# Last-quarter tail rebuilt as four row/hidden pieces with bias matmuls, plus a PE warm-up and a rotated quarter loop on TensorE

A Trainium2 kernel in raw Bass, reviewed for correctness before it was run.

## The reference

~~~python
import numpy as np
import jax
import jax.numpy as jnp
def _softmax(x, axis=-1):
    return jax.nn.softmax(x, axis=axis)
def _gelu(x):
    return jax.nn.gelu(x, approximate=True)
def _silu(x):
    return jax.nn.silu(x)
def _sigmoid(x):
    return jax.nn.sigmoid(x)
def _layernorm(x, axis=-1, eps=1e-05):
    m = jnp.mean(x, axis=axis, keepdims=True)
    v = jnp.var(x, axis=axis, keepdims=True)
    return (x - m) / jnp.sqrt(v + eps)
def _scatter_add(tgt, idx, src, axis=0):
    return tgt.at[idx].add(src)
def _segment_sum(src, seg, n):
    return jax.ops.segment_sum(src, seg, n)
kernel_name = 'mk_rec_standalone_d1_rec_r8_aebe8f'
def setup_inputs(seed: int=0):
    np.random.seed(seed)
    _w = jnp.asarray
    def _rec_inputs():
        import jax
        import jax.numpy as jnp
        _rk = jax.random.key(seed)
        r_w_features = jax.random.uniform(jax.random.fold_in(_rk, 1), (1024, 5120), jnp.float32, 0.0, 1)
        r_b_features = jax.random.uniform(jax.random.fold_in(_rk, 2), (1024, 5120), jnp.float32, 0.0, 1)
        r_white_to_move = jax.random.uniform(jax.random.fold_in(_rk, 3), (1024, 1), jnp.float32, 0.0, 0.999707)
        return (r_w_features, r_b_features, r_white_to_move)
    r_w_features, r_b_features, r_white_to_move = _rec_inputs()
    def _L0_rec_setup():
        import jax, jax.numpy as jnp
        import numpy as np
        INPUT_LAYER_SIZE = 5120
        L1, L2, L3 = (256, 32, 32)
        key = jax.random.key(seed)
        ks = jax.random.split(key, 12)
        B = 512
        w_features = jax.random.uniform(ks[0], (B, INPUT_LAYER_SIZE), dtype=jnp.float32)
        b_features = jax.random.uniform(ks[1], (B, INPUT_LAYER_SIZE), dtype=jnp.float32)
        white_to_move = jax.random.uniform(ks[2], (B, 1), dtype=jnp.float32)
        s_in = 1.0 / np.sqrt(INPUT_LAYER_SIZE)
        s1 = 1.0 / np.sqrt(2 * L1)
        s2 = 1.0 / np.sqrt(L2)
        s3 = 1.0 / np.sqrt(L3)
        W_in = jax.random.uniform(ks[3], (L1, INPUT_LAYER_SIZE), jnp.float32, -s_in, s_in)
        b_in = jax.random.uniform(ks[4], (L1,), jnp.float32, -s_in, s_in)
        W1 = jax.random.uniform(ks[5], (L2, 2 * L1), jnp.float32, -s1, s1)
        b1 = jax.random.uniform(ks[6], (L2,), jnp.float32, -s1, s1)
        W2 = jax.random.uniform(ks[7], (L3, L2), jnp.float32, -s2, s2)
        b2 = jax.random.uniform(ks[8], (L3,), jnp.float32, -s2, s2)
        W3 = jax.random.uniform(ks[9], (1, L3), jnp.float32, -s3, s3)
        b3 = jax.random.uniform(ks[10], (1,), jnp.float32, -s3, s3)
        return {'w_features': w_features, 'b_features': b_features, 'white_to_move': white_to_move, 'W_in': W_in, 'b_in': b_in, 'W1': W1, 'b1': b1, 'W2': W2, 'b2': b2, 'W3': W3, 'b3': b3}
    _L0_rec_all = _L0_rec_setup()
    _L0_rec_in = {k: v for k, v in _L0_rec_all.items() if k in ('W_in', 'b_in', 'W1', 'b1', 'W2', 'b2', 'W3', 'b3')}
    del _L0_rec_all
    return {'r_w_features': r_w_features, 'r_b_features': r_b_features, 'r_white_to_move': r_white_to_move, 'L0_rec_W_in': _L0_rec_in['W_in'], 'L0_rec_b_in': _L0_rec_in['b_in'], 'L0_rec_W1': _L0_rec_in['W1'], 'L0_rec_b1': _L0_rec_in['b1'], 'L0_rec_W2': _L0_rec_in['W2'], 'L0_rec_b2': _L0_rec_in['b2'], 'L0_rec_W3': _L0_rec_in['W3'], 'L0_rec_b3': _L0_rec_in['b3']}
def reference(r_w_features, r_b_features, r_white_to_move, L0_rec_W_in, L0_rec_b_in, L0_rec_W1, L0_rec_b1, L0_rec_W2, L0_rec_b2, L0_rec_W3, L0_rec_b3):
    import jax
    import jax.numpy as jnp
    def _L0_rec_ref(w_features, b_features, white_to_move, W_in, b_in, W1, b1, W2, b2, W3, b3):
        import jax, jax.numpy as jnp
        import numpy as np
        INPUT_LAYER_SIZE = 5120
        L1, L2, L3 = (256, 32, 32)
        white = w_features @ W_in.T + b_in
        black = b_features @ W_in.T + b_in
        wb = jnp.concatenate([white, black], axis=1)
        bw = jnp.concatenate([black, white], axis=1)
        accum = white_to_move * wb + (1.0 - white_to_move) * bw
        h1 = jnp.clip(accum, 0.0, 1.0)
        h2 = jnp.clip(h1 @ W1.T + b1, 0.0, 1.0)
        h3 = jnp.clip(h2 @ W2.T + b2, 0.0, 1.0)
        return h3 @ W3.T + b3
    y = _L0_rec_ref(r_w_features, r_b_features, r_white_to_move, L0_rec_W_in, L0_rec_b_in, L0_rec_W1, L0_rec_b1, L0_rec_W2, L0_rec_b2, L0_rec_W3, L0_rec_b3)
    return y
_drawn_inputs = setup_inputs
def setup_inputs(seed=0):
    import zlib
    import numpy as np
    out = dict(_drawn_inputs(seed))
    spreads = {}
    factors = {}
    for name, (base, spread) in spreads.items():
        noise = np.random.default_rng([zlib.crc32(name.encode()), seed]).standard_normal(out[name].shape)
        drawn = base * np.exp(spread * noise) if base else spread * noise
        out[name] = jnp.asarray(drawn.astype(out[name].dtype))
    for name, factor in factors.items():
        out[name] = (out[name] * factor).astype(out[name].dtype)
    return out
~~~

## The kernel before

This version passed the check below.

~~~python
import numpy as np
import concourse.bass as bass
import concourse.mybir as mybir
from concourse.alu_op_type import AluOpType as ALU
ROWS = 1024
FEATURES = 5120
HIDDEN = 256
NARROW = 32
P = 128
K_TILES = FEATURES // P
M_TILES = HIDDEN // P
QUARTERS = 4
Q_ROWS = ROWS // QUARTERS
COLS = 2 * Q_ROWS
GROUP = 2
GROUPS = K_TILES // GROUP
SLOTS = 4
TURNS = GROUPS // SLOTS
ALL_TURNS = TURNS * QUARTERS
MLP_CHUNKS = 2 * HIDDEN // P
LAYER1_AFTER, LAYER2_AFTER, LAYER3_AFTER = 7, 12, 16
MIX_AFTER, RECTIFY_AFTER = 3, 5
BLOCKS = P // NARROW
B_ROWS = Q_ROWS // BLOCKS
W1_AT = 0
B_IN_AT = W1_AT + MLP_CHUNKS * NARROW
B1_AT = B_IN_AT + M_TILES
B2_AT = B1_AT + 1
B3_AT = B2_AT + 1
W2_AT = B3_AT + 1
W3_AT = W2_AT + P
SMALL_COLS = W3_AT + BLOCKS
def nnue_program(nc, features, w_in, white_to_move, small, out):
    f32, f32r = mybir.dt.float32, mybir.dt.float32r
    ACT = mybir.ActivationFunctionType
    from contextlib import ExitStack
    with ExitStack() as ctx:
        def sb(name, shape, dt=f32):
            return ctx.enter_context(nc.sbuf_tensor(name, shape, dt))
        def sem(name):
            return ctx.enter_context(nc.semaphore(name))
        w_hi = sb("w_hi", [P, K_TILES * HIDDEN], f32r)
        w_lo = sb("w_lo", [P, K_TILES * HIDDEN], f32r)
        w_raw = sb("w_raw", [P, SLOTS, GROUP * HIDDEN])
        x_raw = sb("x_raw", [P, SLOTS, GROUP * COLS])
        x_hi = sb("x_hi", [P, SLOTS, GROUP * COLS], f32r)
        x_lo = sb("x_lo", [P, SLOTS, GROUP * COLS], f32r)
        params = sb("params", [P, SMALL_COLS])
        side = sb("side", [P, ROWS])
        colours = sb("colours", [P, M_TILES, COLS])
        swing = sb("swing", [P, M_TILES, Q_ROWS])
        mixed = sb("mixed", [P, M_TILES, 2, Q_ROWS])
        rect = sb("rect", [P, M_TILES, 2, Q_ROWS])
        h1_hi = sb("h1_hi", [P, M_TILES, 2, Q_ROWS], f32r)
        h1_lo = sb("h1_lo", [P, M_TILES, 2, Q_ROWS], f32r)
        w1_parts = sb("w1_parts", [P, MLP_CHUNKS, P], f32r)
        low1 = sb("low1", [NARROW, Q_ROWS])
        pre2 = sb("pre2", [NARROW, Q_ROWS])
        h2 = sb("h2", [P, B_ROWS])
        rect3 = sb("rect3", [P, B_ROWS])
        h3 = sb("h3", [P, B_ROWS])
        scores = sb("scores", [BLOCKS, QUARTERS * B_ROWS])
        acc = ctx.enter_context(nc.psum_tensor("acc", [P, 2 * QUARTERS, 512], f32))
        layer1 = acc[:, 0, 0:Q_ROWS]
        layer2 = acc[:, 0, Q_ROWS:Q_ROWS + B_ROWS]
        layer3 = acc[0:BLOCKS, 1, 0:B_ROWS]
        params_in = sem("params_in")
        side_in = sem("side_in")
        w_in_slot = [sem(f"w_in_slot{s}") for s in range(SLOTS)]
        x_in_slot = [sem(f"x_in_slot{s}") for s in range(SLOTS)]
        first_w_in = sem("first_w_in")
        first_x_in = sem("first_x_in")
        w_hi_ready = sem("w_hi_ready")
        w_lo_ready = sem("w_lo_ready")
        x_hi_ready = sem("x_hi_ready")
        x_lo_ready = sem("x_lo_ready")
        x_used = sem("x_used")
        first_acc_ready = sem("first_acc_ready")
        colours_ready = sem("colours_ready")
        mix_step = sem("mix_step")
        rect_ready = sem("rect_ready")
        h1_hi_ready = sem("h1_hi_ready")
        h1_ready = sem("h1_ready")
        w1_zero = sem("w1_zero")
        w1_hi_ready = sem("w1_hi_ready")
        w1_ready = sem("w1_ready")
        layer1_ready = sem("layer1_ready")
        low1_ready = sem("low1_ready")
        pre2_ready = sem("pre2_ready")
        h2_ready = sem("h2_ready")
        layer2_ready = sem("layer2_ready")
        rect3_ready = sem("rect3_ready")
        h3_ready = sem("h3_ready")
        layer3_ready = sem("layer3_ready")
        scores_ready = sem("scores_ready")
        out_done = sem("out_done")
        MIX_STEPS = 4
        mixed_steps = lambda q, m: MIX_STEPS * (M_TILES * q + m)
        block = ctx.enter_context(nc.Block())
        @block.sync
        def _(sp):
            def load_w(group, s):
                sp.dma_start(w_raw[:, s, :], w_in[:, bass.ds(group * (GROUP * HIDDEN), GROUP * HIDDEN)]
                             ).then_inc(w_in_slot[s], 16)
            def load_x(group, s):
                sp.dma_start(x_raw[:, s, :], features[bass.ds(group, 1), :, :].rearrange("a p n -> (a p) n")
                             ).then_inc(x_in_slot[s], 16)
            sp.dma_start(x_raw[:, 0, 0:COLS], features[0, :, 0:COLS]).then_inc(first_x_in, 16)
            sp.dma_start(x_raw[:, 0, COLS:], features[0, :, COLS:]).then_inc(x_in_slot[0], 16)
            for s in range(1, SLOTS):
                load_w(s, s)
                load_x(s, s)
            with sp.Fori(1, TURNS) as turn:
                for s in range(SLOTS):
                    sp.wait_ge(w_lo_ready, ((turn - 1) * SLOTS + s + 1) * GROUP)
                    load_w(turn * SLOTS + s, s)
                    sp.wait_ge(x_lo_ready, ((turn - 1) * SLOTS + s + 1) * GROUP)
                    load_x(turn * SLOTS + s, s)
            with sp.Fori(TURNS, ALL_TURNS) as turn:
                for s in range(SLOTS):
                    sp.wait_ge(x_lo_ready, ((turn - 1) * SLOTS + s + 1) * GROUP)
                    load_x(turn * SLOTS + s, s)
            sp.wait_ge(scores_ready, QUARTERS)
            sp.dma_start(out.rearrange("a (q b r) -> (a b) q r", q=QUARTERS, b=BLOCKS),
                         scores[:, :].rearrange("b (q r) -> b q r", q=QUARTERS)).then_inc(out_done, 16)
            sp.wait_ge(out_done, 16)
        @block.gpsimd
        def _(pool):
            pool.dma_start(params[:, :], small).then_inc(params_in, 16)
            pool.dma_start(side[:, :], white_to_move.to_broadcast([P, ROWS])).then_inc(side_in, 16)
            nc.gpsimd.memset(w1_parts[:, :, 2 * NARROW:].bitcast(f32), 0.0).then_inc(w1_zero, 1)
        @block.scalar
        def _(act):
            def split_w(turn, s, group):
                act.wait_ge(w_in_slot[s], 16 * (turn + 1))
                nc.scalar.activation(w_hi[:, bass.ds(group * (GROUP * HIDDEN), GROUP * HIDDEN)],
                                     w_raw[:, s, :], ACT.Copy).then_inc(w_hi_ready, GROUP)
            def split_x(turn, s, group, first=False):
                act.wait_ge(x_in_slot[s], 16 * (turn + 1))
                if not first:
                    act.wait_ge(x_used, group - SLOTS + 1)
                nc.scalar.activation(x_hi[:, s, :], x_raw[:, s, :], ACT.Copy).then_inc(x_hi_ready, GROUP)
            def evacuate(q, m):
                if m < M_TILES - 1:
                    act.wait_ge(first_acc_ready, q + 1)
                else:
                    act.wait_ge(x_used, GROUPS * (q + 1))
                nc.scalar.activation(colours[:, m, :], acc[:, bass.ds(2 * q + m, 1), :]
                                     .rearrange("p a n -> p (a n)"), ACT.Identity,
                                     bias=params[:, B_IN_AT + m:B_IN_AT + m + 1]
                                     ).then_inc(colours_ready, 1)
            def rectify(q, m):
                act.wait_ge(mix_step, mixed_steps(q, m) + MIX_STEPS)
                nc.scalar.activation(rect[:, m, :, :], mixed[:, m, :, :], ACT.Relu
                                     ).then_inc(rect_ready, 1)
            def rectify3(q):
                act.wait_ge(layer2_ready, q + 1)
                nc.scalar.activation(rect3[:, :], layer2, ACT.Relu,
                                     bias=params[:, B2_AT:B2_AT + 1]).then_inc(rect3_ready, 1)
            def write_scores(q):
                act.wait_ge(layer3_ready, q + 1)
                nc.scalar.activation(scores[:, bass.ds(q * B_ROWS, B_ROWS)], layer3, ACT.Identity,
                                     bias=params[0:BLOCKS, B3_AT:B3_AT + 1]).then_inc(scores_ready, 1)
            act.dma_start(w_raw[:, 0, 0:HIDDEN], w_in[:, 0:HIDDEN]).then_inc(first_w_in, 16)
            act.dma_start(w_raw[:, 0, HIDDEN:], w_in[:, HIDDEN:GROUP * HIDDEN]).then_inc(w_in_slot[0], 16)
            for k, (w_in_sem, x_in_sem) in enumerate([(first_w_in, first_x_in),
                                                      (w_in_slot[0], x_in_slot[0])]):
                act.wait_ge(w_in_sem, 16)
                nc.scalar.activation(w_hi[:, k * HIDDEN:(k + 1) * HIDDEN],
                                     w_raw[:, 0, k * HIDDEN:(k + 1) * HIDDEN], ACT.Copy
                                     ).then_inc(w_hi_ready, 1)
                act.wait_ge(x_in_sem, 16)
                nc.scalar.activation(x_hi[:, 0, k * COLS:(k + 1) * COLS],
                                     x_raw[:, 0, k * COLS:(k + 1) * COLS], ACT.Copy
                                     ).then_inc(x_hi_ready, 1)
            for s in range(1, SLOTS):
                split_w(0, s, s)
                split_x(0, s, s, first=True)
            with act.Fori(1, TURNS) as turn:
                for s in range(SLOTS):
                    split_w(turn, s, turn * SLOTS + s)
                    split_x(turn, s, turn * SLOTS + s)
            act.wait_ge(params_in, 16)
            nc.scalar.activation(w1_parts[:, :, 0:NARROW], params[:, W1_AT:B_IN_AT].rearrange(
                "p (c n) -> p c n", c=MLP_CHUNKS), ACT.Copy).then_inc(w1_hi_ready, 1)
            with act.Fori(1, QUARTERS) as q:
                for g in range(GROUPS):
                    split_x(q * TURNS + g // SLOTS, g % SLOTS, q * GROUPS + g)
                    if g == MIX_AFTER:
                        for m in range(M_TILES):
                            evacuate(q - 1, m)
                    if g == RECTIFY_AFTER:
                        for m in range(M_TILES):
                            rectify(q - 1, m)
                    if g == LAYER2_AFTER + SLOTS - 1:
                        rectify3(q - 1)
                    if g == LAYER3_AFTER + SLOTS - 1:
                        write_scores(q - 1)
            evacuate(QUARTERS - 1, 0)
            rectify(QUARTERS - 1, 0)
            evacuate(QUARTERS - 1, 1)
            rectify(QUARTERS - 1, 1)
            rectify3(QUARTERS - 1)
            write_scores(QUARTERS - 1)
        @block.vector
        def _(dve):
            def split_w(group, s):
                dve.wait_ge(w_hi_ready, (group + 1) * GROUP)
                cols = bass.ds(group * (GROUP * HIDDEN), GROUP * HIDDEN)
                nc.vector.tensor_tensor(w_lo[:, cols], w_raw[:, s, :], w_hi[:, cols].bitcast(f32),
                                        ALU.subtract).then_inc(w_lo_ready, GROUP)
            def split_x(group, s):
                dve.wait_ge(x_hi_ready, (group + 1) * GROUP)
                nc.vector.tensor_tensor(x_lo[:, s, :], x_raw[:, s, :], x_hi[:, s, :].bitcast(f32),
                                        ALU.subtract).then_inc(x_lo_ready, GROUP)
            def mix(q, m):
                white = colours[:, m, 0:Q_ROWS]
                black = colours[:, m, Q_ROWS:2 * Q_ROWS]
                done = mixed_steps(q, m)
                dve.wait_ge(colours_ready, M_TILES * q + m + 1)
                nc.vector.tensor_tensor(swing[:, m, :], white, black, ALU.subtract
                                        ).then_inc(mix_step, 1)
                dve.wait_ge(mix_step, done + 1)
                nc.vector.tensor_tensor(swing[:, m, :], swing[:, m, :],
                                        side[:, bass.ds(q * Q_ROWS, Q_ROWS)], ALU.mult
                                        ).then_inc(mix_step, 1)
                dve.wait_ge(mix_step, done + 2)
                nc.vector.tensor_tensor(mixed[:, m, 0, :], black, swing[:, m, :], ALU.add
                                        ).then_inc(mix_step, 1)
                nc.vector.tensor_tensor(mixed[:, m, 1, :], white, swing[:, m, :], ALU.subtract
                                        ).then_inc(mix_step, 1)
            def clip1(q, m):
                dve.wait_ge(mix_step, mixed_steps(q, m) + MIX_STEPS)
                nc.vector.tensor_scalar(h1_hi[:, m, :, :], mixed[:, m, :, :], 0.0, 1.0, ALU.max, ALU.min
                                        ).then_inc(h1_hi_ready, 1)
                dve.wait_ge(h1_hi_ready, M_TILES * q + m + 1)
                dve.wait_ge(rect_ready, M_TILES * q + m + 1)
                nc.vector.scalar_tensor_tensor(h1_lo[:, m, :, :], rect[:, m, :, :], 1.0,
                                               h1_hi[:, m, :, :].bitcast(f32), ALU.min, ALU.subtract
                                               ).then_inc(h1_ready, 1)
            def clip2(q):
                dve.wait_ge(layer1_ready, q + 1)
                nc.vector.tensor_copy(low1[:, :], layer1[NARROW:2 * NARROW, :]).then_inc(low1_ready, 1)
                dve.wait_ge(low1_ready, q + 1)
                nc.vector.scalar_tensor_tensor(pre2[:, :], layer1[0:NARROW, :],
                                               params[0:NARROW, B1_AT:B1_AT + 1], low1[:, :],
                                               ALU.add, ALU.add).then_inc(pre2_ready, 1)
                dve.wait_ge(pre2_ready, q + 1)
                for b in range(BLOCKS):
                    last = nc.vector.tensor_scalar(h2[b * NARROW:(b + 1) * NARROW, :],
                                                   pre2[:, b * B_ROWS:(b + 1) * B_ROWS],
                                                   0.0, 1.0, ALU.max, ALU.min)
                last.then_inc(h2_ready, 1)
            def cap3(q):
                dve.wait_ge(rect3_ready, q + 1)
                nc.vector.tensor_scalar(h3[:, :], rect3[:, :], 1.0, None, ALU.min).then_inc(h3_ready, 1)
            for k in range(GROUP):
                w_cols, x_cols = (slice(k * n, (k + 1) * n) for n in (HIDDEN, COLS))
                dve.wait_ge(w_hi_ready, k + 1)
                nc.vector.tensor_tensor(w_lo[:, w_cols], w_raw[:, 0, w_cols],
                                        w_hi[:, w_cols].bitcast(f32), ALU.subtract).then_inc(w_lo_ready, 1)
                dve.wait_ge(x_hi_ready, k + 1)
                nc.vector.tensor_tensor(x_lo[:, 0, x_cols], x_raw[:, 0, x_cols],
                                        x_hi[:, 0, x_cols].bitcast(f32), ALU.subtract
                                        ).then_inc(x_lo_ready, 1)
            for s in range(1, SLOTS):
                split_w(s, s)
                split_x(s, s)
            with dve.Fori(1, TURNS) as turn:
                for s in range(SLOTS):
                    split_w(turn * SLOTS + s, s)
                    split_x(turn * SLOTS + s, s)
            dve.wait_ge(side_in, 16)
            dve.wait_ge(w1_hi_ready, 1)
            w1 = params[:, W1_AT:B_IN_AT].rearrange("p (c n) -> p c n", c=MLP_CHUNKS)
            nc.vector.tensor_tensor(w1_parts[:, :, NARROW:2 * NARROW], w1,
                                    w1_parts[:, :, 0:NARROW].bitcast(f32), ALU.subtract
                                    ).then_inc(w1_ready, 1)
            with dve.Fori(1, QUARTERS) as q:
                for g in range(GROUPS):
                    split_x(q * GROUPS + g, g % SLOTS)
                    if g == MIX_AFTER:
                        for m in range(M_TILES):
                            mix(q - 1, m)
                    if g == RECTIFY_AFTER:
                        for m in range(M_TILES):
                            clip1(q - 1, m)
                    if g == LAYER1_AFTER + SLOTS - 1:
                        clip2(q - 1)
                    if g == LAYER3_AFTER + SLOTS - 2:
                        cap3(q - 1)
            for m in range(M_TILES):
                mix(QUARTERS - 1, m)
                clip1(QUARTERS - 1, m)
            clip2(QUARTERS - 1)
            cap3(QUARTERS - 1)
        @block.tensor
        def _(pe):
            def bank(q, m):
                return acc[:, bass.ds(2 * q + m, 1), :].rearrange("p a n -> p (a n)")
            def parts(g, k, m):
                at = (g * GROUP + k) * HIDDEN + m * P
                cols = slice(k * COLS, (k + 1) * COLS)
                return (w_hi[:, at:at + P], w_lo[:, at:at + P],
                        x_hi[:, g % SLOTS, cols], x_lo[:, g % SLOTS, cols])
            def first_group():
                for k in range(GROUP):
                    pe.wait_ge(w_hi_ready, k + 1)
                    pe.wait_ge(x_hi_ready, k + 1)
                    for m in range(M_TILES):
                        wh, wl, xh, xl = parts(0, k, m)
                        nc.tensor.matmul(bank(0, m), wh, xh, start=k == 0, stop=False)
                    pe.wait_ge(w_lo_ready, k + 1)
                    for m in range(M_TILES):
                        wh, wl, xh, xl = parts(0, k, m)
                        nc.tensor.matmul(bank(0, m), wl, xh, start=False, stop=False)
                    pe.wait_ge(x_lo_ready, k + 1)
                    for m in range(M_TILES):
                        wh, wl, xh, xl = parts(0, k, m)
                        last = nc.tensor.matmul(bank(0, m), wh, xl, start=False, stop=False)
                last.then_inc(x_used, 1)
            def multiply(q, groups, first_quarter=False):
                done = groups[-1] + 1
                if first_quarter:
                    pe.wait_ge(w_hi_ready, done * GROUP)
                    pe.wait_ge(w_lo_ready, done * GROUP)
                pe.wait_ge(x_hi_ready, (q * GROUPS + done) * GROUP)
                pe.wait_ge(x_lo_ready, (q * GROUPS + done) * GROUP)
                for m in range(M_TILES):
                    for g in groups:
                        for k in range(GROUP):
                            wh, wl, xh, xl = parts(g, k, m)
                            opens, closes = g == 0 and k == 0, g == GROUPS - 1 and k == GROUP - 1
                            nc.tensor.matmul(bank(q, m), wh, xh, start=opens, stop=False)
                            nc.tensor.matmul(bank(q, m), wh, xl, start=False, stop=False)
                            last = nc.tensor.matmul(bank(q, m), wl, xh, start=False, stop=closes)
                    if done == GROUPS and m < M_TILES - 1:
                        last.then_inc(first_acc_ready, 1)
                last.then_inc(x_used, len(groups))
            def small_layer1(q, m):
                pe.wait_ge(h1_ready, M_TILES * q + m + 1)
                for half in range(2):
                    for part in (h1_hi, h1_lo):
                        opens = m == 0 and half == 0 and part is h1_hi
                        closes = m == M_TILES - 1 and half == 1 and part is h1_lo
                        last = nc.tensor.matmul(layer1, w1_parts[:, half * M_TILES + m, :],
                                                part[:, m, half, :], start=opens, stop=closes)
                if m == M_TILES - 1:
                    last.then_inc(layer1_ready, 1)
            def small_layer2(q):
                pe.wait_ge(h2_ready, q + 1)
                nc.tensor.matmul(layer2, params[:, W2_AT:W2_AT + P], h2[:, :],
                                 start=True, stop=True).then_inc(layer2_ready, 1)
            def small_layer3(q):
                pe.wait_ge(h3_ready, q + 1)
                nc.tensor.matmul(layer3, params[:, W3_AT:W3_AT + BLOCKS], h3[:, :],
                                 start=True, stop=True).then_inc(layer3_ready, 1)
            first_group()
            for g in range(1, GROUPS - 2):
                multiply(0, [g], first_quarter=True)
            multiply(0, [GROUPS - 2, GROUPS - 1], first_quarter=True)
            pe.wait_ge(w1_zero, 1)
            pe.wait_ge(w1_ready, 1)
            with pe.Fori(1, QUARTERS) as q:
                for g in range(GROUPS - 2):
                    multiply(q, [g])
                    if g == LAYER1_AFTER:
                        for m in range(M_TILES):
                            small_layer1(q - 1, m)
                    if g == LAYER2_AFTER:
                        small_layer2(q - 1)
                    if g == LAYER3_AFTER:
                        small_layer3(q - 1)
                multiply(q, [GROUPS - 2, GROUPS - 1])
            for m in range(M_TILES):
                small_layer1(QUARTERS - 1, m)
            small_layer2(QUARTERS - 1)
            small_layer3(QUARTERS - 1)
def _lay_out(r_w_features, r_b_features, r_white_to_move, W_in, b_in, W1, b1, W2, b2, W3, b3):
    def stream(x):
        return np.asarray(x).reshape(QUARTERS, Q_ROWS, GROUPS, GROUP, P).transpose(0, 2, 4, 3, 1)
    features = np.stack([stream(r_w_features), stream(r_b_features)], axis=4)
    features = np.ascontiguousarray(features).reshape(QUARTERS * GROUPS, P, GROUP * COLS)
    w_in = np.ascontiguousarray(np.asarray(W_in).reshape(HIDDEN, K_TILES, P).transpose(2, 1, 0))
    small = np.zeros((P, SMALL_COLS), np.float32)
    small[:, W1_AT:B_IN_AT] = np.asarray(W1).reshape(NARROW, MLP_CHUNKS, P).transpose(2, 1, 0).reshape(P, -1)
    small[:, B_IN_AT:B1_AT] = np.asarray(b_in).reshape(M_TILES, P).T
    small[:NARROW, B1_AT] = np.asarray(b1)
    for b in range(BLOCKS):
        rows = slice(b * NARROW, (b + 1) * NARROW)
        small[rows, B2_AT] = np.asarray(b2)
        small[b, B3_AT] = np.asarray(b3)[0]
        small[rows, W2_AT + b * NARROW:W2_AT + (b + 1) * NARROW] = np.asarray(W2).T
        small[rows, W3_AT + b] = np.asarray(W3)[0]
    return {
        "features": features,
        "w_in": w_in.reshape(P, K_TILES * HIDDEN),
        "white_to_move": np.ascontiguousarray(r_white_to_move).reshape(1, ROWS),
        "small": small,
    }
def kernel(r_w_features, r_b_features, r_white_to_move, L0_rec_W_in, L0_rec_b_in, L0_rec_W1, L0_rec_b1,
           L0_rec_W2, L0_rec_b2, L0_rec_W3, L0_rec_b3):
    import concourse.bacc as bacc
    from concourse.bass_utils import run_bass_kernel_spmd
    arrays = _lay_out(r_w_features, r_b_features, r_white_to_move, L0_rec_W_in, L0_rec_b_in, L0_rec_W1,
                      L0_rec_b1, L0_rec_W2, L0_rec_b2, L0_rec_W3, L0_rec_b3)
    nc = bacc.Bacc("TRN2", target_bir_lowering=False, num_devices=1)
    args = [nc.dram_tensor(f"{n}_dram", a.shape, mybir.dt.float32, kind="ExternalInput").ap()
            for n, a in arrays.items()]
    out = nc.dram_tensor("scores_dram", (1, ROWS), mybir.dt.float32, kind="ExternalOutput").ap()
    nnue_program(nc, *args, out)
    result = run_bass_kernel_spmd(nc, [{f"{n}_dram": a for n, a in arrays.items()}], core_ids=[0])
    return result.results[0]["scores_dram"].reshape(ROWS, 1)
~~~

## The change

The change shortens the tail after the last feature group. The final four groups of quarter 3 are held in the four slots and multiplied as four (hidden tile, row half) pieces. ScalarE evacuation, the VectorE colour mix and the first narrow layer of one piece can then run under the matmuls of the next. In that tail, biases enter PSUM through one-row matmuls opened early, and layer 1 runs in plain fp32 into 32-column tiles, so each layer needs a single clip. Eight zero matmuls warm the PE while the first loads arrive, and the quarter loop is rotated so that only the last four groups of quarter 3 are left after it.

~~~diff
--- before.py
+++ after.py
@@ -17,20 +17,27 @@
 SLOTS = 4
 TURNS = GROUPS // SLOTS
 ALL_TURNS = TURNS * QUARTERS
 MLP_CHUNKS = 2 * HIDDEN // P
-LAYER1_AFTER, LAYER2_AFTER, LAYER3_AFTER = 7, 12, 16
+LAYER1_AFTER, LAYER2_AFTER, LAYER3_AFTER = 7, 12, 15
 MIX_AFTER, RECTIFY_AFTER = 3, 5
 BLOCKS = P // NARROW
 B_ROWS = Q_ROWS // BLOCKS
+HALVES = 2
+H_ROWS = Q_ROWS // HALVES
+PIECES = [(m, h) for m in range(M_TILES) for h in range(HALVES)]
+WARM_UP = 8
 W1_AT = 0
 B_IN_AT = W1_AT + MLP_CHUNKS * NARROW
 B1_AT = B_IN_AT + M_TILES
 B2_AT = B1_AT + 1
 B3_AT = B2_AT + 1
 W2_AT = B3_AT + 1
 W3_AT = W2_AT + P
-SMALL_COLS = W3_AT + BLOCKS
+B1_ROW_AT = W3_AT + BLOCKS
+B2_ROW_AT = B1_ROW_AT + P
+B3_ROW_AT = B2_ROW_AT + P
+SMALL_COLS = B3_ROW_AT + BLOCKS
 def nnue_program(nc, features, w_in, white_to_move, small, out):
     f32, f32r = mybir.dt.float32, mybir.dt.float32r
     ACT = mybir.ActivationFunctionType
     from contextlib import ExitStack
@@ -46,9 +53,9 @@
         x_hi = sb("x_hi", [P, SLOTS, GROUP * COLS], f32r)
         x_lo = sb("x_lo", [P, SLOTS, GROUP * COLS], f32r)
         params = sb("params", [P, SMALL_COLS])
         side = sb("side", [P, ROWS])
-        colours = sb("colours", [P, M_TILES, COLS])
+        colours = sb("colours", [P, M_TILES, 2, Q_ROWS])
         swing = sb("swing", [P, M_TILES, Q_ROWS])
         mixed = sb("mixed", [P, M_TILES, 2, Q_ROWS])
         rect = sb("rect", [P, M_TILES, 2, Q_ROWS])
         h1_hi = sb("h1_hi", [P, M_TILES, 2, Q_ROWS], f32r)
@@ -58,13 +65,19 @@
         pre2 = sb("pre2", [NARROW, Q_ROWS])
         h2 = sb("h2", [P, B_ROWS])
         rect3 = sb("rect3", [P, B_ROWS])
         h3 = sb("h3", [P, B_ROWS])
+        ones = sb("ones", [1, B_ROWS])
+        zeros = sb("zeros", [P, 512], mybir.dt.bfloat16)
         scores = sb("scores", [BLOCKS, QUARTERS * B_ROWS])
         acc = ctx.enter_context(nc.psum_tensor("acc", [P, 2 * QUARTERS, 512], f32))
         layer1 = acc[:, 0, 0:Q_ROWS]
         layer2 = acc[:, 0, Q_ROWS:Q_ROWS + B_ROWS]
         layer3 = acc[0:BLOCKS, 1, 0:B_ROWS]
+        last1 = acc[:, 2, 0:B_ROWS]
+        last2 = acc[:, 3, 0:B_ROWS]
+        last3 = acc[0:BLOCKS, 4, 0:B_ROWS]
+        warm_out = acc[:, 2 * QUARTERS - 1, :]
         params_in = sem("params_in")
         side_in = sem("side_in")
         w_in_slot = [sem(f"w_in_slot{s}") for s in range(SLOTS)]
         x_in_slot = [sem(f"x_in_slot{s}") for s in range(SLOTS)]
@@ -74,9 +87,10 @@
         w_lo_ready = sem("w_lo_ready")
         x_hi_ready = sem("x_hi_ready")
         x_lo_ready = sem("x_lo_ready")
         x_used = sem("x_used")
-        first_acc_ready = sem("first_acc_ready")
+        zeros_ready = sem("zeros_ready")
+        ones_ready = sem("ones_ready")
         colours_ready = sem("colours_ready")
         mix_step = sem("mix_step")
         rect_ready = sem("rect_ready")
         h1_hi_ready = sem("h1_hi_ready")
@@ -92,8 +106,18 @@
         rect3_ready = sem("rect3_ready")
         h3_ready = sem("h3_ready")
         layer3_ready = sem("layer3_ready")
         scores_ready = sem("scores_ready")
+        piece_acc_ready = sem("piece_acc_ready")
+        piece_out = sem("piece_out")
+        piece_step = sem("piece_step")
+        last1_ready = sem("last1_ready")
+        last_h2_ready = sem("last_h2_ready")
+        last2_ready = sem("last2_ready")
+        last_h3_ready = sem("last_h3_ready")
+        last3_ready = sem("last3_ready")
+        last_scores_ready = sem("last_scores_ready")
+        PIECE_STEPS = 5
         out_done = sem("out_done")
         MIX_STEPS = 4
         mixed_steps = lambda q, m: MIX_STEPS * (M_TILES * q + m)
         block = ctx.enter_context(nc.Block())
@@ -119,16 +143,18 @@
             with sp.Fori(TURNS, ALL_TURNS) as turn:
                 for s in range(SLOTS):
                     sp.wait_ge(x_lo_ready, ((turn - 1) * SLOTS + s + 1) * GROUP)
                     load_x(turn * SLOTS + s, s)
-            sp.wait_ge(scores_ready, QUARTERS)
+            sp.wait_ge(scores_ready, QUARTERS - 1)
+            sp.wait_ge(last_scores_ready, 1)
             sp.dma_start(out.rearrange("a (q b r) -> (a b) q r", q=QUARTERS, b=BLOCKS),
                          scores[:, :].rearrange("b (q r) -> b q r", q=QUARTERS)).then_inc(out_done, 16)
             sp.wait_ge(out_done, 16)
         @block.gpsimd
         def _(pool):
             pool.dma_start(params[:, :], small).then_inc(params_in, 16)
             pool.dma_start(side[:, :], white_to_move.to_broadcast([P, ROWS])).then_inc(side_in, 16)
+            nc.gpsimd.memset(ones[:, :], 1.0).then_inc(ones_ready, 1)
             nc.gpsimd.memset(w1_parts[:, :, 2 * NARROW:].bitcast(f32), 0.0).then_inc(w1_zero, 1)
         @block.scalar
         def _(act):
             def split_w(turn, s, group):
@@ -140,14 +166,11 @@
                 if not first:
                     act.wait_ge(x_used, group - SLOTS + 1)
                 nc.scalar.activation(x_hi[:, s, :], x_raw[:, s, :], ACT.Copy).then_inc(x_hi_ready, GROUP)
             def evacuate(q, m):
-                if m < M_TILES - 1:
-                    act.wait_ge(first_acc_ready, q + 1)
-                else:
-                    act.wait_ge(x_used, GROUPS * (q + 1))
-                nc.scalar.activation(colours[:, m, :], acc[:, bass.ds(2 * q + m, 1), :]
-                                     .rearrange("p a n -> p (a n)"), ACT.Identity,
+                act.wait_ge(x_used, GROUPS * (q + 1))
+                nc.scalar.activation(colours[:, m, :, :], acc[:, bass.ds(2 * q + m, 1), :]
+                                     .rearrange("p a (c n) -> p (a c) n", c=2), ACT.Identity,
                                      bias=params[:, B_IN_AT + m:B_IN_AT + m + 1]
                                      ).then_inc(colours_ready, 1)
             def rectify(q, m):
                 act.wait_ge(mix_step, mixed_steps(q, m) + MIX_STEPS)
@@ -193,16 +216,18 @@
                         for m in range(M_TILES):
                             rectify(q - 1, m)
                     if g == LAYER2_AFTER + SLOTS - 1:
                         rectify3(q - 1)
-                    if g == LAYER3_AFTER + SLOTS - 1:
+                    if g == GROUPS - 1:
                         write_scores(q - 1)
-            evacuate(QUARTERS - 1, 0)
-            rectify(QUARTERS - 1, 0)
-            evacuate(QUARTERS - 1, 1)
-            rectify(QUARTERS - 1, 1)
-            rectify3(QUARTERS - 1)
-            write_scores(QUARTERS - 1)
+            for n, (m, h) in enumerate(PIECES):
+                rows = slice(h * H_ROWS, (h + 1) * H_ROWS)
+                act.wait_ge(piece_acc_ready, n + 1)
+                nc.scalar.activation(colours[:, m, :, rows],
+                                     acc[:, 2 * (QUARTERS - 1) + m, :]
+                                     .rearrange("p (c n) -> p c n", c=2)[:, :, rows], ACT.Identity,
+                                     bias=params[:, B_IN_AT + m:B_IN_AT + m + 1]
+                                     ).then_inc(piece_out, 1)
         @block.vector
         def _(dve):
             def split_w(group, s):
                 dve.wait_ge(w_hi_ready, (group + 1) * GROUP)
@@ -213,10 +238,9 @@
                 dve.wait_ge(x_hi_ready, (group + 1) * GROUP)
                 nc.vector.tensor_tensor(x_lo[:, s, :], x_raw[:, s, :], x_hi[:, s, :].bitcast(f32),
                                         ALU.subtract).then_inc(x_lo_ready, GROUP)
             def mix(q, m):
-                white = colours[:, m, 0:Q_ROWS]
-                black = colours[:, m, Q_ROWS:2 * Q_ROWS]
+                white, black = colours[:, m, 0, :], colours[:, m, 1, :]
                 done = mixed_steps(q, m)
                 dve.wait_ge(colours_ready, M_TILES * q + m + 1)
                 nc.vector.tensor_tensor(swing[:, m, :], white, black, ALU.subtract
                                         ).then_inc(mix_step, 1)
@@ -253,8 +277,27 @@
                 last.then_inc(h2_ready, 1)
             def cap3(q):
                 dve.wait_ge(rect3_ready, q + 1)
                 nc.vector.tensor_scalar(h3[:, :], rect3[:, :], 1.0, None, ALU.min).then_inc(h3_ready, 1)
+            def mix_piece(n, m, h):
+                rows = slice(h * H_ROWS, (h + 1) * H_ROWS)
+                white, black = colours[:, m, 0, rows], colours[:, m, 1, rows]
+                turn = swing[:, m, rows]
+                done = PIECE_STEPS * n
+                dve.wait_ge(piece_out, n + 1)
+                nc.vector.tensor_tensor(turn, white, black, ALU.subtract).then_inc(piece_step, 1)
+                dve.wait_ge(piece_step, done + 1)
+                last_q = (QUARTERS - 1) * Q_ROWS
+                nc.vector.tensor_tensor(turn, turn, side[:, last_q + h * H_ROWS:last_q + (h + 1) * H_ROWS],
+                                        ALU.mult).then_inc(piece_step, 1)
+                dve.wait_ge(piece_step, done + 2)
+                nc.vector.tensor_tensor(mixed[:, m, 0, rows], black, turn, ALU.add).then_inc(piece_step, 1)
+                nc.vector.tensor_tensor(mixed[:, m, 1, rows], white, turn, ALU.subtract
+                                        ).then_inc(piece_step, 1)
+                dve.wait_ge(piece_step, done + 4)
+                nc.vector.tensor_scalar(mixed[:, m, :, rows], mixed[:, m, :, rows], 0.0, 1.0,
+                                        ALU.max, ALU.min).then_inc(piece_step, 1)
+            nc.vector.memset(zeros[:, :], 0.0).then_inc(zeros_ready, 1)
             for k in range(GROUP):
                 w_cols, x_cols = (slice(k * n, (k + 1) * n) for n in (HIDDEN, COLS))
                 dve.wait_ge(w_hi_ready, k + 1)
                 nc.vector.tensor_tensor(w_lo[:, w_cols], w_raw[:, 0, w_cols],
@@ -288,13 +331,16 @@
                     if g == LAYER1_AFTER + SLOTS - 1:
                         clip2(q - 1)
                     if g == LAYER3_AFTER + SLOTS - 2:
                         cap3(q - 1)
-            for m in range(M_TILES):
-                mix(QUARTERS - 1, m)
-                clip1(QUARTERS - 1, m)
-            clip2(QUARTERS - 1)
-            cap3(QUARTERS - 1)
+            for n, (m, h) in enumerate(PIECES):
+                mix_piece(n, m, h)
+            dve.wait_ge(last1_ready, 1)
+            nc.vector.tensor_scalar(h2[:, :], last1, 0.0, 1.0, ALU.max, ALU.min).then_inc(last_h2_ready, 1)
+            dve.wait_ge(last2_ready, 1)
+            nc.vector.tensor_scalar(h3[:, :], last2, 0.0, 1.0, ALU.max, ALU.min).then_inc(last_h3_ready, 1)
+            dve.wait_ge(last3_ready, 1)
+            nc.vector.tensor_copy(scores[:, (QUARTERS - 1) * B_ROWS:], last3).then_inc(last_scores_ready, 1)
         @block.tensor
         def _(pe):
             def bank(q, m):
                 return acc[:, bass.ds(2 * q + m, 1), :].rearrange("p a n -> p (a n)")
@@ -318,26 +364,46 @@
                     for m in range(M_TILES):
                         wh, wl, xh, xl = parts(0, k, m)
                         last = nc.tensor.matmul(bank(0, m), wh, xl, start=False, stop=False)
                 last.then_inc(x_used, 1)
-            def multiply(q, groups, first_quarter=False):
-                done = groups[-1] + 1
+            def multiply(q, g, first_quarter=False):
                 if first_quarter:
-                    pe.wait_ge(w_hi_ready, done * GROUP)
-                    pe.wait_ge(w_lo_ready, done * GROUP)
-                pe.wait_ge(x_hi_ready, (q * GROUPS + done) * GROUP)
-                pe.wait_ge(x_lo_ready, (q * GROUPS + done) * GROUP)
+                    pe.wait_ge(w_hi_ready, (g + 1) * GROUP)
+                    pe.wait_ge(w_lo_ready, (g + 1) * GROUP)
+                pe.wait_ge(x_hi_ready, (q * GROUPS + g + 1) * GROUP)
+                pe.wait_ge(x_lo_ready, (q * GROUPS + g + 1) * GROUP)
                 for m in range(M_TILES):
-                    for g in groups:
-                        for k in range(GROUP):
-                            wh, wl, xh, xl = parts(g, k, m)
-                            opens, closes = g == 0 and k == 0, g == GROUPS - 1 and k == GROUP - 1
-                            nc.tensor.matmul(bank(q, m), wh, xh, start=opens, stop=False)
-                            nc.tensor.matmul(bank(q, m), wh, xl, start=False, stop=False)
-                            last = nc.tensor.matmul(bank(q, m), wl, xh, start=False, stop=closes)
-                    if done == GROUPS and m < M_TILES - 1:
-                        last.then_inc(first_acc_ready, 1)
-                last.then_inc(x_used, len(groups))
+                    for k in range(GROUP):
+                        wh, wl, xh, xl = parts(g, k, m)
+                        opens, closes = g == 0 and k == 0, g == GROUPS - 1 and k == GROUP - 1
+                        nc.tensor.matmul(bank(q, m), wh, xh, start=opens, stop=False)
+                        nc.tensor.matmul(bank(q, m), wh, xl, start=False, stop=False)
+                        last = nc.tensor.matmul(bank(q, m), wl, xh, start=False, stop=closes)
+                last.then_inc(x_used, 1)
+            def multiply_piece(m, h):
+                rows = slice(h * H_ROWS, (h + 1) * H_ROWS)
+                out_piece = acc[:, 2 * (QUARTERS - 1) + m, :].rearrange("p (c n) -> p c n", c=2)[:, :, rows]
+                for g in range(GROUPS - SLOTS, GROUPS):
+                    for k in range(GROUP):
+                        wh, wl, xh, xl = parts(g, k, m)
+                        xh, xl = (x.rearrange("p (c n) -> p c n", c=2)[:, :, rows] for x in (xh, xl))
+                        nc.tensor.matmul(out_piece, wh, xh, start=False, stop=False)
+                        nc.tensor.matmul(out_piece, wh, xl, start=False, stop=False)
+                        last = nc.tensor.matmul(out_piece, wl, xh, start=False,
+                                                stop=h == HALVES - 1 and g == GROUPS - 1 and k == GROUP - 1)
+                last.then_inc(piece_acc_ready, 1)
+            def last_layer1(n, m, h):
+                pe.wait_ge(piece_step, PIECE_STEPS * (n + 1))
+                for half in range(2):
+                    c = half * M_TILES + m
+                    for b in range(h * BLOCKS // HALVES, (h + 1) * BLOCKS // HALVES):
+                        last = nc.tensor.matmul(
+                            last1[b * NARROW:(b + 1) * NARROW, :],
+                            params[:, W1_AT + c * NARROW:W1_AT + (c + 1) * NARROW],
+                            mixed[:, m, half, b * B_ROWS:(b + 1) * B_ROWS],
+                            start=False, stop=m == M_TILES - 1 and half == 1, tile_position=(0, b * NARROW))
+                if n == len(PIECES) - 1:
+                    last.then_inc(last1_ready, 1)
             def small_layer1(q, m):
                 pe.wait_ge(h1_ready, M_TILES * q + m + 1)
                 for half in range(2):
                     for part in (h1_hi, h1_lo):
@@ -354,29 +420,46 @@
             def small_layer3(q):
                 pe.wait_ge(h3_ready, q + 1)
                 nc.tensor.matmul(layer3, params[:, W3_AT:W3_AT + BLOCKS], h3[:, :],
                                  start=True, stop=True).then_inc(layer3_ready, 1)
+            pe.wait_ge(zeros_ready, 1)
+            for _ in range(WARM_UP):
+                nc.tensor.matmul(warm_out, zeros[:, 0:P], zeros[:, :], start=True, stop=True)
             first_group()
-            for g in range(1, GROUPS - 2):
-                multiply(0, [g], first_quarter=True)
-            multiply(0, [GROUPS - 2, GROUPS - 1], first_quarter=True)
-            pe.wait_ge(w1_zero, 1)
-            pe.wait_ge(w1_ready, 1)
+            for g in range(1, GROUPS - SLOTS):
+                multiply(0, g, first_quarter=True)
             with pe.Fori(1, QUARTERS) as q:
-                for g in range(GROUPS - 2):
-                    multiply(q, [g])
+                pe.wait_ge(w_hi_ready, K_TILES)
+                pe.wait_ge(w_lo_ready, K_TILES)
+                for g in range(GROUPS - SLOTS, GROUPS):
+                    multiply(q - 1, g)
+                for g in range(GROUPS - SLOTS):
+                    multiply(q, g)
                     if g == LAYER1_AFTER:
+                        pe.wait_ge(w1_zero, 1)
+                        pe.wait_ge(w1_ready, 1)
                         for m in range(M_TILES):
                             small_layer1(q - 1, m)
                     if g == LAYER2_AFTER:
                         small_layer2(q - 1)
                     if g == LAYER3_AFTER:
                         small_layer3(q - 1)
-                multiply(q, [GROUPS - 2, GROUPS - 1])
-            for m in range(M_TILES):
-                small_layer1(QUARTERS - 1, m)
-            small_layer2(QUARTERS - 1)
-            small_layer3(QUARTERS - 1)
+            pe.wait_ge(ones_ready, 1)
+            for to, at, width in ((last1, B1_ROW_AT, P), (last2, B2_ROW_AT, P), (last3, B3_ROW_AT, BLOCKS)):
+                nc.tensor.matmul(to, params[0:1, at:at + width], ones[:, :], start=True, stop=False)
+            pe.wait_ge(x_hi_ready, QUARTERS * K_TILES)
+            pe.wait_ge(x_lo_ready, QUARTERS * K_TILES)
+            for n, (m, h) in enumerate(PIECES):
+                multiply_piece(m, h)
+                if n >= 1:
+                    last_layer1(n - 1, *PIECES[n - 1])
+            last_layer1(len(PIECES) - 1, *PIECES[-1])
+            pe.wait_ge(last_h2_ready, 1)
+            nc.tensor.matmul(last2, params[:, W2_AT:W2_AT + P], h2[:, :],
+                             start=False, stop=True).then_inc(last2_ready, 1)
+            pe.wait_ge(last_h3_ready, 1)
+            nc.tensor.matmul(last3, params[:, W3_AT:W3_AT + BLOCKS], h3[:, :],
+                             start=False, stop=True).then_inc(last3_ready, 1)
 def _lay_out(r_w_features, r_b_features, r_white_to_move, W_in, b_in, W1, b1, W2, b2, W3, b3):
     def stream(x):
         return np.asarray(x).reshape(QUARTERS, Q_ROWS, GROUPS, GROUP, P).transpose(0, 2, 4, 3, 1)
     features = np.stack([stream(r_w_features), stream(r_b_features)], axis=4)
@@ -385,8 +468,11 @@
     small = np.zeros((P, SMALL_COLS), np.float32)
     small[:, W1_AT:B_IN_AT] = np.asarray(W1).reshape(NARROW, MLP_CHUNKS, P).transpose(2, 1, 0).reshape(P, -1)
     small[:, B_IN_AT:B1_AT] = np.asarray(b_in).reshape(M_TILES, P).T
     small[:NARROW, B1_AT] = np.asarray(b1)
+    small[0, B1_ROW_AT:B2_ROW_AT] = np.tile(np.asarray(b1), BLOCKS)
+    small[0, B2_ROW_AT:B3_ROW_AT] = np.tile(np.asarray(b2), BLOCKS)
+    small[0, B3_ROW_AT:] = np.asarray(b3)[0]
     for b in range(BLOCKS):
         rows = slice(b * NARROW, (b + 1) * NARROW)
         small[rows, B2_AT] = np.asarray(b2)
         small[b, B3_AT] = np.asarray(b3)[0]
~~~

## The check

The check is the build for the chip, then a run in the instruction-level simulator with its race detector on. The run must end, and the outputs must be finite and agree with the reference within bounds. The ways it can end:

A. it passes
B. a data race: two accesses to the same memory (SBUF, PSUM or DRAM) that nothing orders, a PSUM bank conflict among them
C. a semaphore race: a wait that different increments can meet, or an increment or clear that is not ordered with a wait and can change what the wait sees
D. deadlock or hang: instructions wait on each other for ever, whether the build finds the cycle, the simulator stops, or the run times out
E. NaN or inf turns up in an output or on the way
F. wrong values: finite, but they differ from the reference by more than the check allows
G. a read of memory that was never written or still holds another tile's data, or an access out of bounds
H. the build refuses the kernel: no space, an operand or instruction that the hardware rules do not allow, or a check of the builder such as low-precision accumulation
I. the chip stops the program with an error

## The review, before the run

**PSUM, last quarter (least trusted).** `PIECES` is (0,0), (0,1), (1,0), (1,1). `multiply_piece(m, h)` writes bank 6+m, columns `rows` of each colour, so both halves of one `m` share a bank and all 128 partitions.
- After piece 0, PE does `last.then_inc(piece_acc_ready, 1)` and goes straight on to piece 1. The first wait comes later, in `last_layer1(0)`: `pe.wait_ge(piece_step, PIECE_STEPS * (n + 1))`.
- ACT passes `act.wait_ge(piece_acc_ready, n + 1)` and reads columns 0:128 and 256:384 of bank 6. PE is meanwhile writing columns 128:256 and 384:512 of bank 6, with 4 groups × 2 × 3 = 24 matmuls.
- Nothing orders that read against those writes. PE never waits on `piece_out` before piece 1.
- Pieces 2 and 3 repeat this in bank 7. Piece 1 against piece 2 is safe, since those are banks 6 and 7.
- The bytes are disjoint, but the Trainium skill's PSUM page says a TensorE write and a ScalarE read of one bank and quadrant collide even at disjoint columns. It asks for guarding by bank, not by address.
- The old code evacuated bank 2q while PE wrote bank 2q+1, so it never did this.

**Other PSUM reuse.**
- `last1`, `last2` and `last3` sit in banks 2, 3 and 4. ACT's evacuations of quarters 1 and 2 precede `h1_ready`, which `small_layer1(1)` and `small_layer1(2)` wait for. Safe.
- Bank 7 takes the warm-up; quarter 3 reopens it with `start=opens`. Safe.
- Each bias matmul opens its own bank with `start=True`, so no open group loses its written bits. `last_layer1` adds onto bits set on all four quadrants.
- The `h == 0` pieces are read before any `stop`. The skill's PSUM page allows a synchronised read of a partial sum, and `stop` changes nothing on the chip.

**Counts.**
- `x_used`: first group 1, then groups 1–15, then 3 × 20 in the loop, giving 76. The largest ACT wait is 79 − 4 + 1 = 76. `evacuate` needs 20, 40 and 60. Safe.
- `w_hi_ready` and `w_lo_ready` reach 40, and `x_hi_ready` and `x_lo_ready` reach 160, as waited.
- `scores_ready` reaches 3 and `last_scores_ready` 1, matching SP.
- `piece_step` gains five per piece from VectorE alone, in order, so PE's waits at 5, 10, 15 and 20 are unambiguous.

**Deadlock.**
- PE's wait for all weights before group 16 needs ACT to reach `split_w` of group 19. The `split_x` of group 18 before it needs `x_used` 15, and PE has 16 by then.
- `write_scores` at g = 19 follows a `split_x` that needs groups through 15. `small_layer3` also follows group 15, and `cap3` at g = 17 needs `x_used` only through group 13. No cycle.
- Tail: PE runs piece 0, piece 1, then layer 1 of piece 0. Every wait has a producer already free to run.

**SBUF reuse.**
- ACT rewrites `colours` after it has itself waited on `mix_step` for quarter 2.
- `mixed` and `swing` are rewritten after `clip1`'s waits on `rect_ready` and `mix_step`.
- `h2` and `h3` are overwritten after `last1_ready` and `last2_ready`, which follow PE's earlier reads.
- `ones`, `zeros` and the new `params` columns are all written, and each is waited for directly or through `w1_ready`. Total SBUF is about 170 KiB.

**Layout and numerics.**
- Feature columns are (k, colour, row), so `"p (c n) -> p c n", c=2` is right.
- Chunk `half * M_TILES + m` matches W1. Blocks 0–1 belong to half 0 and 2–3 to half 1. `np.tile(b1, BLOCKS)` matches the partition order.
- fp32 layer 1 loses no precision against the split form.
- `tile_position=(0, b * NARROW)` agrees with the output's start partitions 0, 32, 64 and 96. It is new here, so a builder refusal has a small chance.

The deciding question is whether the detector works at bank granularity. If it compares bytes only, this version passes the detector at these disjoint columns.

A 0.23, B 0.63, C 0.02, D 0.02, E 0.01, F 0.02, G 0.02, H 0.04, I 0.01.
Forecast: B

## The result

The version failed with a data race.

~~~text
PsumBankConflict: PSUM bank conflict (core 0): Activation READ(acc) and the earlier PE WRITE(acc) both use PSUM bank 6, partitions 0-31, and nothing orders them: the earlier instruction is PE instruction #979 and engine Activation is only synchronized with PE instructions through #977. Two engines may not access one 2048-byte PSUM bank within the same 32-partition quadrant at the same time, reads included and whether or not their bytes overlap (here partitions 0-127 on PE and 0-127 on Activation): the bank is one single-ported RAM per partition and the hardware does not arbitrate. On trn2 the NEFF runs to completion and NRT reports TRAINIUM_NC_ERROR_TYPE_PSUM_COLLISION (NRT_EXEC_COMPLETED_WITH_ERR, code 1004), a colliding read can return corrupted data and a colliding Activation or DVE write is mostly dropped; measured for every pairing of a PE write, an Activation read or write and a DVE read or write in one block, clean across quadrants and across banks. Order the two with a semaphore wait, or put them on different banks. (neuron-cc's scheduler fences such pairs, in a pass concourse does not run; Tile serializes the accesses to each PSUM bank.)
Prior Instruction I-1550 :  PE Matmult out=[dt.float32@acc_set+3200:[[4096, 128], [256, 2], [1, 128]]] in=[dt.float32r@x_lo_set+128:[[4096, 128], [256, 2], [1, 128]], dt.float32r@w_hi_set+8192:[[10240, 128], [1, 128]]] start_tensor_calc=False stop_tensor_calc=False tile_size=(128, 128) tile_position=(0, 0) 
Current Instruction I-481 : ACT Activation wait:S[piece_acc_ready]>=1 out=[dt.float32@colours_set:[[1024, 128], [256, 2], [1, 128]]] in=[dt.float32@acc_set+3072:[[4096, 128], [256, 2], [1, 128]], dt.float32@params_set+128:[[525, 128], [1, 1]], 1, 0] func=ActivationFunctionType.Identity  update:S[piece_out]++1
~~~

## The repair

A later version passed the same check. Against the failing version:

~~~diff
--- before.py
+++ after.py
@@ -22,10 +22,11 @@
 MIX_AFTER, RECTIFY_AFTER = 3, 5
 BLOCKS = P // NARROW
 B_ROWS = Q_ROWS // BLOCKS
+LATE = 3
 HALVES = 2
 H_ROWS = Q_ROWS // HALVES
-PIECES = [(m, h) for m in range(M_TILES) for h in range(HALVES)]
-WARM_UP = 8
+PIECES = [(m, h) for h in range(HALVES) for m in range(M_TILES)]
+WARM_UP = 11
 W1_AT = 0
 B_IN_AT = W1_AT + MLP_CHUNKS * NARROW
 B1_AT = B_IN_AT + M_TILES
@@ -365,31 +366,42 @@
                         wh, wl, xh, xl = parts(0, k, m)
                         last = nc.tensor.matmul(bank(0, m), wh, xl, start=False, stop=False)
                 last.then_inc(x_used, 1)
-            def multiply(q, g, first_quarter=False):
-                if first_quarter:
+            def multiply(q, g, new_weights=False):
+                if new_weights:
                     pe.wait_ge(w_hi_ready, (g + 1) * GROUP)
                     pe.wait_ge(w_lo_ready, (g + 1) * GROUP)
                 pe.wait_ge(x_hi_ready, (q * GROUPS + g + 1) * GROUP)
                 pe.wait_ge(x_lo_ready, (q * GROUPS + g + 1) * GROUP)
+                goes_on = g >= GROUPS - LATE
                 for m in range(M_TILES):
                     for k in range(GROUP):
                         wh, wl, xh, xl = parts(g, k, m)
-                        opens, closes = g == 0 and k == 0, g == GROUPS - 1 and k == GROUP - 1
-                        nc.tensor.matmul(bank(q, m), wh, xh, start=opens, stop=False)
-                        nc.tensor.matmul(bank(q, m), wh, xl, start=False, stop=False)
-                        last = nc.tensor.matmul(bank(q, m), wl, xh, start=False, stop=closes)
+                        opens = g == 0 and k == 0
+                        closes = g in (GROUPS - LATE - 1, GROUPS - 1) and k == GROUP - 1
+                        nc.tensor.matmul(bank(q, m), wh, xh, start=opens, stop=False,
+                                         skip_group_check=goes_on)
+                        nc.tensor.matmul(bank(q, m), wh, xl, start=False, stop=False,
+                                         skip_group_check=goes_on)
+                        last = nc.tensor.matmul(bank(q, m), wl, xh, start=False, stop=closes,
+                                                skip_group_check=goes_on)
                 last.then_inc(x_used, 1)
             def multiply_piece(m, h):
-                rows = slice(h * H_ROWS, (h + 1) * H_ROWS)
-                out_piece = acc[:, 2 * (QUARTERS - 1) + m, :].rearrange("p (c n) -> p c n", c=2)[:, :, rows]
-                for g in range(GROUPS - SLOTS, GROUPS):
+                def split(x):
+                    return x.rearrange("p (c n) -> p c n", c=2)[:, :, h * H_ROWS:(h + 1) * H_ROWS]
+                first = (m, h) == PIECES[0]
+                to = split(acc[:, 2 * (QUARTERS - 1) + m, :])
+                for g in range(GROUPS - LATE, GROUPS):
+                    if first:
+                        ready = ((QUARTERS - 1) * GROUPS + g + 1) * GROUP
+                        pe.wait_ge(x_hi_ready, ready)
+                        pe.wait_ge(x_lo_ready, ready)
                     for k in range(GROUP):
                         wh, wl, xh, xl = parts(g, k, m)
-                        xh, xl = (x.rearrange("p (c n) -> p c n", c=2)[:, :, rows] for x in (xh, xl))
-                        nc.tensor.matmul(out_piece, wh, xh, start=False, stop=False)
-                        nc.tensor.matmul(out_piece, wh, xl, start=False, stop=False)
-                        last = nc.tensor.matmul(out_piece, wl, xh, start=False,
-                                                stop=h == HALVES - 1 and g == GROUPS - 1 and k == GROUP - 1)
+                        closes = g == GROUPS - 1 and k == GROUP - 1
+                        nc.tensor.matmul(to, wh, split(xh), start=False, stop=False, skip_group_check=True)
+                        nc.tensor.matmul(to, wh, split(xl), start=False, stop=False, skip_group_check=True)
+                        last = nc.tensor.matmul(to, wl, split(xh), start=False, stop=closes,
+                                                skip_group_check=True)
                 last.then_inc(piece_acc_ready, 1)
             def last_layer1(n, m, h):
                 pe.wait_ge(piece_step, PIECE_STEPS * (n + 1))
@@ -425,14 +437,12 @@
             for _ in range(WARM_UP):
                 nc.tensor.matmul(warm_out, zeros[:, 0:P], zeros[:, :], start=True, stop=True)
             first_group()
-            for g in range(1, GROUPS - SLOTS):
-                multiply(0, g, first_quarter=True)
+            for g in range(1, GROUPS - LATE):
+                multiply(0, g, new_weights=True)
             with pe.Fori(1, QUARTERS) as q:
-                pe.wait_ge(w_hi_ready, K_TILES)
-                pe.wait_ge(w_lo_ready, K_TILES)
-                for g in range(GROUPS - SLOTS, GROUPS):
-                    multiply(q - 1, g)
-                for g in range(GROUPS - SLOTS):
+                for g in range(GROUPS - LATE, GROUPS):
+                    multiply(q - 1, g, new_weights=True)
+                for g in range(GROUPS - LATE):
                     multiply(q, g)
                     if g == LAYER1_AFTER:
                         pe.wait_ge(w1_zero, 1)
@@ -446,9 +456,9 @@
             pe.wait_ge(ones_ready, 1)
             for to, at, width in ((last1, B1_ROW_AT, P), (last2, B2_ROW_AT, P), (last3, B3_ROW_AT, BLOCKS)):
                 nc.tensor.matmul(to, params[0:1, at:at + width], ones[:, :], start=True, stop=False)
-            pe.wait_ge(x_hi_ready, QUARTERS * K_TILES)
-            pe.wait_ge(x_lo_ready, QUARTERS * K_TILES)
             for n, (m, h) in enumerate(PIECES):
+                if n >= M_TILES:
+                    pe.wait_ge(piece_out, n - M_TILES + 1)
                 multiply_piece(m, h)
                 if n >= 1:
                     last_layer1(n - 1, *PIECES[n - 1])
@@ -471,7 +481,7 @@
     small[:NARROW, B1_AT] = np.asarray(b1)
     small[0, B1_ROW_AT:B2_ROW_AT] = np.tile(np.asarray(b1), BLOCKS)
     small[0, B2_ROW_AT:B3_ROW_AT] = np.tile(np.asarray(b2), BLOCKS)
-    small[0, B3_ROW_AT:] = np.asarray(b3)[0]
+    small[0, B3_ROW_AT:SMALL_COLS] = np.asarray(b3)[0]
     for b in range(BLOCKS):
         rows = slice(b * NARROW, (b + 1) * NARROW)
         small[rows, B2_AT] = np.asarray(b2)
~~~

## Which parts matter

Each of these was run through the same check:

- only the part of the repair at lines 449 to 474 (from `pe.wait_ge(x_hi_ready, QUARTERS * K_TILES)`) of the failing version: failed with a data race ("RaceCondition: Single-core race (core 0) / READ(x_hi) without proper synchronization with prior op WRITE(x_hi) which is Activation instruction #121, but this READ is only synchronized with Activation instructions through #120. / Prior Instruction I-464 : ACT Activation out=[dt.float32r@x_hi_set+2048:[[4096, 128], [1, 1024]]] in=[dt.float32@x_raw_set+2048:[[4096, 128], [1, 1024]], 0, 1, 0] func=ActivationFunctionType.Copy  update:S[x_hi_ready]+=2")
- the repair without its part at lines 377 to 392 (from `opens, closes = g == 0 and k == 0, g == GROUPS - 1 and k == GROUP - 1`) of the failing version: failed with a data race ("RaceCondition: Single-core race (core 0) / READ(x_hi) without proper synchronization with prior op WRITE(x_hi) which is Activation instruction #121, but this READ is only synchronized with Activation instructions through #120. / Prior Instruction I-464 : ACT Activation out=[dt.float32r@x_hi_set+2048:[[4096, 128], [1, 1024]]] in=[dt.float32@x_raw_set+2048:[[4096, 128], [1, 1024]], 0, 1, 0] func=ActivationFunctionType.Copy  update:S[x_hi_ready]+=2")
- the repair without its part at lines 449 to 474 (from `pe.wait_ge(x_hi_ready, QUARTERS * K_TILES)`) of the failing version: passed the check

## Why

The fault is the order `PIECES = [(m, h) for m in range(M_TILES) for h in range(HALVES)]` together with `multiply_piece`, which writes bank 6+m. The pieces run (0,0), (0,1), (1,0), (1,1), so pieces 0 and 1 both use bank 6 and pieces 2 and 3 both use bank 7.

In PE's code order, piece 0 ends with `last.then_inc(piece_acc_ready, 1)`. Piece 1 follows with no wait at all. PE's first wait after piece 0 is `pe.wait_ge(piece_step, PIECE_STEPS * (n + 1))` in `last_layer1` for piece 0, which stands after piece 1. ScalarE passes `act.wait_ge(piece_acc_ready, n + 1)` as soon as piece 0 is done. It then reads bank 6 while PE may already be writing bank 6.

The addresses in the message confirm this:
- The ScalarE read starts at `acc_set+3072`. 3072 is 6 × 512, so this is bank 6, row half 0: piece 0.
- The PE write starts at `acc_set+3200`, 128 columns further: row half 1, which is piece 1.
- Its weights are at `w_hi_set+8192`, which is (16 × 2 + 0) × 256. With `x_lo_set+128` as the moving operand, this is group 16, k = 0, product `wh, xl`: the second matmul of piece 1.
- ScalarE is synchronised through #977. That fits the last matmul of piece 0, with #978 and #979 as the first two of piece 1.

The bytes are disjoint, but the conflict is judged by bank and quadrant.

**What removes it.** The repair changes the order to `[(m, h) for h in range(HALVES) for m in range(M_TILES)]`, so the banks go 6, 7, 6, 7. ScalarE's read of a piece now runs beside PE's writes to the other bank. Before piece 2 returns to bank 6, PE has run `last_layer1` for piece 0. That waits for `piece_step` 5, and VectorE reaches 5 only after its wait on `piece_out` 1, which the ScalarE read raises. Piece 3 is held behind piece 1's read of bank 7 by `piece_step` 10 in the same way. This is a cure: the accesses are really ordered or sit in different banks.

**What the runs of parts show.**
- The repair without lines 449 to 474 passed. That version has no `pe.wait_ge(piece_out, n - M_TILES + 1)`, so this wait is redundant in the new order.
- Lines 449 to 474 alone failed with a different race. They delete the two waits on `QUARTERS * K_TILES`, and the old `multiply_piece` has none of its own. `x_hi_set+2048` is slot 2, which among the piece groups is group 18. By the code, groups 16 and 17 are already covered: PE waited on `h3_ready`, and VectorE runs `cap3` after `split_x` at g = 17.
- Dropping lines 377 to 392 while keeping 449 to 474 gave the same message. The x waits must stand in one of the two places. Neither failing run tests the bank order, because each stopped on this other race.

In the old order, `if n >= M_TILES` would still put no wait before piece 1, so by the code that wait alone would not cure the conflict (not run).

`WARM_UP = 11` and `B3_ROW_AT:SMALL_COLS`, which names the same columns, have nothing to do with the fault. `LATE = 3` and the waits moved into the first piece put nothing between ScalarE's read and the next piece.

**Not settled.** By the code, the `PIECES` line alone would remove this conflict (not run). The failing version stopped at ScalarE's read of piece 0. Whether the new `stop` flags and `skip_group_check` are needed for reads of the still open groups is therefore not shown.

## On a chip

Yes, whenever ScalarE's read and PE's next piece overlap in time, and nothing in the code prevents it. The Trainium skill's page on PSUM says the hardware does not arbitrate such a pair, even at disjoint columns: the run completes with status 1004 and the read mostly returns wrong data. The tool message agrees, saying that a colliding read can return corrupted data.

## The review in hindsight

The forecast and the cause were both right. The deciding step was listing `PIECES` as (bank, half) pairs and then looking for PE's first wait after piece 0: "PE never waits on `piece_out` before piece 1." It also marked the pairs correctly: pieces 0 and 1 in bank 6, pieces 2 and 3 in bank 7, and piece 1 against piece 2 safe.

It did not take disjoint columns as a reason to pass the code. It applied the rule of guarding by bank. The remaining doubt, "If it compares bytes only, this version passes", concerned the detector and not the code.

Its list already held the cure: had the pieces alternated between banks 6 and 7, the wait in `last_layer1` would have ordered each return to a bank.

## What to carry to other kernels

When a PSUM result is split into pieces so that evacuation overlaps the next matmuls, write down the bank of each piece in issue order. Neighbouring pieces that cover the same 32-partition quadrants must be in different banks, or the PE must wait for the evacuation first; disjoint columns of one bank are not enough. If pieces alternate between banks, check that a wait already in the PE's stream covers the read before the bank comes round again. When a wait is moved into a helper, keep the old one until the new one is there: removing the x waits without their replacement gave a second race here.
